# A change to a kernel

A Trainium2 kernel in raw Bass. Each change is traced through the code before it is run; then its result is given, and at the end why.

## The inputs

From the reference program:

~~~python
kernel_name = 'mk_hybrid_d1_jaxref_r8_85aea2'
~~~

The reference program's inputs, by name, type and shape:

~~~text
L0_attn_a_x: float32 [1, 2048, 256]
L0_attn_a_Wq: float32 [256, 256]
L0_attn_a_Wk: float32 [256, 256]
L0_attn_a_Wv: float32 [256, 256]
L0_attn_a_Wo: float32 [256, 256]
L0_attn_a_bo: float32 [256]
L0_attn_b_wq_w: float32 [256, 256]
L0_attn_b_wq_b: float32 [256]
L0_attn_b_wk_w: float32 [256, 256]
L0_attn_b_wk_b: float32 [256]
L0_attn_b_wkl_w: float32 [256, 64]
L0_attn_b_wkl_b: float32 [64]
L0_attn_b_wv_w: float32 [256, 256]
L0_attn_b_wv_b: float32 [256]
L0_attn_b_wvl_w: float32 [256, 64]
L0_attn_b_wvl_b: float32 [64]
L0_attn_b_upk_w: float32 [16, 64, 16]
L0_attn_b_upk_b: float32 [16, 16]
L0_attn_b_upv_w: float32 [16, 64, 16]
L0_attn_b_upv_b: float32 [16, 16]
L0_attn_b_wo_w: float32 [256, 256]
L0_attn_b_wo_b: float32 [256]
L0_ffn_gate_w: float32 [64, 256]
L0_ffn_gu_w: float32 [64, 128, 256]
L0_ffn_dp_w: float32 [64, 256, 64]
L0_ffn_sh_gate_w: float32 [64, 256]
L0_ffn_sh_up_w: float32 [64, 256]
L0_ffn_sh_down_w: float32 [256, 64]
L0_ffn_sh_gate1_w: float32 [1, 256]
~~~

## The kernel

This version passes the check below. Parts that the changes do not touch are left out, as marked.

~~~python
from contextlib import ExitStack
import numpy as np
import concourse.bass as bass
from concourse import mybir
F32 = mybir.dt.float32
F32R = mybir.dt.float32r
BF16 = mybir.dt.bfloat16
F16 = mybir.dt.float16
I32 = mybir.dt.int32
U32 = mybir.dt.uint32
ALU = mybir.AluOpType
ACT = mybir.ActivationFunctionType
AX = mybir.AxisListType
P = 128
S = 2048
E = 256
T = S // P
KC = E // P
QB = 512
NB = S // QB
TPB = QB // P
H = 16
D = E // H
DL = 64
EPS = 1e-5
NEG = -1e30
VLOW = -3e38
Q_PLACES, K_PLACES = (slice(0, 2), slice(2, 3)), (slice(0, 3, 2), slice(1, 2))
TERMS = 3
HALF = P // 2
ROW_BIAS = TERMS * D
ROW_MAX = [ROW_BIAS + 2, ROW_BIAS]
GH = 4
G = H // GH
UP, DOWN = list(range(NB)), list(range(NB))[::-1]
BLOCKS = [(g, b) for g in range(G) for b in (UP if g < G - 1 else DOWN)]
NP = 3
FILL = 256
NSTAGE, NSTAGE_HEAD = (8, 6), 4
NMAX, NPV = 3, 1
NCHUNK = 6
NEXP = 64
EI = 64
TOPK = 8
GC = NEXP + 2
EW = KC * 2 * EI + E // 2
HT = T // 2
HALVES = [range(HT, T), range(HT)]
SLOTS = HT * P * TOPK
NG = SLOTS // P
NBLK = 2 * NG
NPAIR = NBLK // 2
NSHARED = T // 2
PAIRS = 2 * NPAIR
PW = 2 * P
NRING, NOUT, NBUF, NFETCH = 5, 2, 2, 3
GATHERS = 4 * NG
EQ = TOPK // 2
SIDE = 2
PIECES = HT * TOPK // EQ
W_SPLITS = [0, 9, 18, 27, 36, 47, 58, NEXP]
EARLY = 4
TEMPS_FROM = 32
LAST_LOAD = 24
SINGLE = 20
OTHER_FROM = NPAIR // 2
W_COLS = {"q": E, "k": E, "v": E, "kl": 2 * DL, "vl": DL, "upk": E, "upv": E}
W_CHUNKS = {"q": KC, "k": KC, "v": KC, "kl": KC, "vl": KC, "upk": 1, "upv": 1}
W_OFF, NWB = {}, 0
# ... lines 70 to 72 left out
NWA = W_OFF["kl"]
W_ORDER = ["q", "k", "v"]
STAGED = ["Q0", "K0", "Q1", "K1"]
PROJECT = ([("Q0", 1), ("K0", 1), ("V", 2), ("Q1", 1), ("K1", 1)],
           [("KM", 2), ("Q0", 1), ("KL", 1), ("VM", 2), ("K0", 1), ("VL", 1), ("Q1", 1), ("K1", 1), ("V", 2)])
SEQUENCE = ([("turn", 0), ("turn", 1), ("project", 0), ("turn", 2), ("project", 1), ("turn", 3), ("project", 2),
# ... lines 79 to 81 left out
EARLY_STEPS = (10, 14, 16, 17, 19, 20, 26, 30, 32, 33, 35, 36, 61, 62)
EARLY_NORM = 40
AHEAD = 2
WARM = {0: 5, 2: 10, 3: 2}
def bank_items(b):
    full = [(hh, [(p, r, c)]) for r in range(TPB) for c in range(b) for p in range(2) for hh in range(2)]
    diagonal = [(hh, [(0, 1, b), (1, 1, b)]) for hh in range(2)]
    diagonal += [(hh, [(p, 0, b), (p, 2, b)]) for p in range(2) for hh in range(2)]
    diagonal += [(hh, [(p, 3, b)]) for p in range(2) for hh in range(2)]
    return full + diagonal
def chunk_row(r):
    return (0, 2, 1, 3)[r]
def chunk_col(b, r, c):
    return c + (2 if r == 0 else 3) if c < b else NCHUNK - 1 if r == 0 else 0
def part_width(b, r, c):
    return P * (r + 1) if c == b else QB
def core_plan():
    SIGNAL, ROWS_BACK, LOAD, CYCLE = 45, 2600, 12000, 2.3
    WEIGHTS, TURN, CTX, PROJECT = 183, 300, 550, 1600
    HALF_LAST = TPB
    maxima = []
    for number, (g, b) in enumerate(BLOCKS):
# ... lines 104 to 118 left out
    at = [0] * 4
# ... lines 120 to 129 left out
    def width(b, j):
        return QB - P * max(0, j - TPB * b)
# ... lines 132 to 155 left out
    def halves(start, widths):
        at_issue = start
        for hh, n in widths:
            weights = max(at_issue, began[hh])
            began[hh] = max(weights + WEIGHTS, ended[hh] + 8)
            ended[hh] = began[hh] + n / CYCLE
            at_issue = weights + 3
        return at_issue
    def whole(end):
        began[:], ended[:] = [end, end], [end, end]
        return end
    while any(at[k] < len(s) for k, s in enumerate(streams)):
# ... lines 168 to 182 left out
        if kind == "max":
            _, g, b, number = item
            hh, parts = bank_items(b)[number]
            issue = halves(start, [(hh, part_width(b, r, c)) for _, r, c in parts])
            for _, _, c in parts:
# ... lines 188 to 192 left out
            uses += 1
            if number == len(bank_items(b)) - 1:
                dve += 300
                reduced[g, b] = dve + 50
# ... lines 197 to 214 left out
            dve = max(dve, act + 50) + 690
            max_bank_free[uses % NMAX] = dve + 50
            uses += 1
            if item[2] == KC - 1:
                contexts_at["turn", g] = dve + 50
        elif kind == "project":
            issue = pe = whole(start + PROJECT)
            dve = max(dve, pe + SIGNAL) + 690
            max_bank_free[uses % NMAX] = dve + 50
            uses += 1
            dve += 5700 * (item[1] % 2)
        elif kind == "qk":
            _, g, b, j, p, e = item
            n = width(b, j)
            issue = halves(start, [(0, n), (1, n)])
            pe = max(ended)
            free = products[e - NP] if e >= NP else 0
            act = max(act, pe + SIGNAL, free) + 170 + 2 * n * 0.832
            exp_bank_free[scored % 2] = act + 50
            scored += 1
            exps[e, p] = act + 50
            if p == 1 and j >= TPB * b:
                pool = max(pool, act + 50) + 740
                exps[e, p] = pool + 50
            if p == 1 and j == T - 1:
                scored_group[g] = pe
        elif kind == "pv":
            _, g, b, j, e = item
            n = width(b, j)
            pe = whole(start + 136 + 4 * n / CYCLE)
            issue = start + 500
            products[e] = pe + SIGNAL
            if j == TPB * (b + 1) - 1:
                act = max(act, pe + SIGNAL) + 600
                summed[g, b] = pv_bank_free = act + 50
                plan.append(("out", g, b))
    return plan
def down_set(n):
    return 0 if n < SINGLE else n % NBUF
def down_before(n):
    return max(k for k in range(n) if down_set(k) == down_set(n))
def expert_plan():
    LAND, STORED, LOADED, SIGNAL, BEHIND = 2.4, 3.2, 6.0, 0.15, 2.5
    COST = {"gather": 1.27, "turn": 0.35, "gate_up": 0.8, "down": 0.5, "index": 0.65, "table": 0.6, "fetch": 1.15,
            "store": 0.4, "silu": 0.4, "out": 0.61, "gate": 0.88, "other": 0.6, "columns": 3.4, "low": 0.75, "high": 0.95, "index_out": 0.3,
            "places": 2.2, "table_out": 0.5, "rows": 2.2, "shares": 4.0, "weights": 1.4, "combine": 0.5}
    FIRST = {"pool": 0.0, "pe": 10.0, "act": 4.5, "dve": 13.0}
    pairs = range(PAIRS)
    map_steps = [("columns", 1)] + [(part, i) for i in range(HT) for part in ("low", "high")]
    map_steps += [("index_out", 1), ("places", 1), ("table_out", 1)]
    pieces = [("shares", 0)]
    for h in range(2):
        pieces += [("rows", h)] + [("weights", i) for i in range(h * PIECES, (h + 1) * PIECES)]
    streams = [("pool", [("gather", m) for m in range(GATHERS)]),
               ("pe", [("index", i) for i in range(HT)] + [("table", 1)]),
               ("pe", [("turn", m) for m in range(2 * NG)]),
               ("pe", [("down", n) for n in pairs]),
               ("pe", [("gate_up", n) for n in pairs]),
               ("act", [("store", m) for m in range(2 * NG)]),
               ("act", [("silu", n) for n in pairs]),
               ("act", [("out", n) for n in pairs]),
               ("act", [("fetch", n) for n in pairs]),
               ("dve", [("gate", n) for n in pairs]),
               ("dve", [("other", n) for n in pairs if n >= OTHER_FROM]),
               ("dve", [("combine", n) for n in range(2 * NG)]),
               ("dve", map_steps),
               ("dve", pieces)]
    free = dict(FIRST)
    done = {}
    def needs(kind, n):
        if kind == "gather":
            if NG <= n < 2 * NG:
                yield "index_out", 1, 0.0
            elif n >= 2 * NG:
                yield "rows", 1, 0.0
                yield "out", NPAIR * (n // NG - 1) - 1, STORED
            if n >= NRING:
                yield ("turn", n - NRING, 0.0) if n < 2 * NG + NRING else ("combine", n - NRING - 2 * NG, 0.0)
        elif kind == "turn":
            yield "gather", n, LAND
            if n >= NBUF:
                yield "store", n - NBUF, 0.0
        elif kind == "index":
            yield "high", n, 0.0
        elif kind == "table":
            yield "places", 1, 0.0
        elif kind == "gate_up":
            h, j = n // NPAIR, n % NPAIR
            yield "fetch", n, 0.0
            if n >= OTHER_FROM:
                yield "other", n, 0.0
# ... lines 306 to 308 left out
        elif kind == "down":
            yield "gate", n, 0.0
            if n == SINGLE + 1 - SINGLE % 2:
                yield "table_out", 1, 0.0
            elif n:
                yield "out", down_before(n), 0.0
# ... lines 315 to 318 left out
        elif kind == "out":
# ... lines 320 to 322 left out
            if n >= LAST_LOAD + NOUT:
                yield "weights", PIECES - 1, STORED
        elif kind in ("fetch", "other"):
            if n >= NFETCH:
                yield "down", n - NFETCH, 0.0
            if 2 * n + 1 >= W_SPLITS[-2]:
                yield "weights", PIECES - 1, LOADED
                yield "out", LAST_LOAD, LOADED
            if n >= NPAIR:
                yield "table_out", 1, 0.0
        elif kind == "store":
            yield "turn", n, 0.0
            if n >= NG:
                yield "gate_up", n // 2, BEHIND
            if n >= TEMPS_FROM:
                yield "index_out", 1, 0.0
                yield "table_out", 1, 0.0
        elif kind == "gate":
            yield "silu", n, 0.0
# ... lines 342 to 352 left out
    def ready(item):
        wanted = list(needs(*item))
        if any((kind, n) not in done for kind, n, _ in wanted):
            return None
        return max([done[kind, n] + after + SIGNAL for kind, n, after in wanted], default=0.0)
    orders = {engine: [] for engine in FIRST}
    at = [0] * len(streams)
# ... lines 360 to 379 left out
def build(nc, A, parts="afbf"):
# ... lines 381 to 383 left out
    with ctx:
        def sem(name):
            return ctx.enter_context(nc.semaphore(name))
        def tile(name, shape, dt=F32, stack=ctx):
            return stack.enter_context(nc.sbuf_tensor(f"{name}_t", shape, dt))
        exp_banks = [ctx.enter_context(nc.psum_tensor(f"exp_banks{i}", [P, 2, QB], F32)) for i in range(2)]
        late_banks = [ctx.enter_context(nc.psum_tensor(f"late_banks{i}", [P, 2, QB], F32)) for i in range(2)]
        max_banks = [late_banks[i // 2][:, i % 2, :] for i in range(NMAX)]
        pv_banks = [late_banks[1][:, 1, :]]
        BANK = [exp_banks[0][:, 0, :], exp_banks[0][:, 1, :], exp_banks[1][:, 0, :], exp_banks[1][:, 1, :],
                *(bank[:, :] for bank in max_banks + pv_banks)]
        NBANK = len(BANK)
# ... lines 396 to 421 left out
        row_keys = [tile("row_keys0", [P, HT, NEXP], F32, routing)]
        route = [tile("route0", [P, HT, NEXP], F32, routing)]
# ... lines 424 to 450 left out
        core = ExitStack()
# ... lines 452 to 467 left out
        weights = tile("weights", [P, NEXP * EW], F32, moe)
# ... lines 469 to 493 left out
        places = tile("places", [P, 2], F32, temps)
# ... lines 495 to 507 left out
        equal = tile("equal", [P, EQ, NEXP], F32, moe)
# ... lines 509 to 511 left out
        row_top = tile("row_top", [P, T, TOPK], F32, moe)
        rows_of = tile("rows_of", [P, T, TOPK], U32, moe)
        weight8 = row_top
# ... lines 515 to 517 left out
        q_rows = nc.dram_tensor("q_rows", [E, TERMS, S], F32).ap()
        k_rows = nc.dram_tensor("k_rows", [E, TERMS, S], F32).ap()
        slope_parts = nc.dram_tensor("slope_parts", [2, H, S], F32).ap()
        one_rows = nc.dram_tensor("one_rows", [2, S], F32).ap()
        token_rows = [nc.dram_tensor(f"token_rows{f}", [S, E], F32).ap() for f in range(2)]
        expert_rows = [[nc.dram_tensor(f"expert_rows{f}{h}", [NBLK * P, E], F32).ap() for h in range(2)] for f in range(2)]
# ... lines 524 to 590 left out
        row_done = sem("row_done")
        rows_ready = sem("rows_ready")
        weight_step = sem("weight_step")
# ... lines 594 to 614 left out
        WITH_HI = ({"T", "Q0", "Q1", "K0", "K1"}, {"Q0", "Q1", "K0", "K1"})
        BY_SCALAR = {"T", "KM", "VM", "KL", "VL"}
        freed, freed_count = [], {bank_free: 0, bank_eased: 0}
        def count_units(sem_of, count):
            for _ in range(count):
                freed_count[sem_of] += 1
                freed.append((sem_of, freed_count[sem_of]))
# ... lines 622 to 639 left out
        MIDDLE = [2, 3, 0, 1]
        order_of = {phase: UP if not i else MIDDLE if phases[i - 1][0] == "f" else DOWN for i, phase in enumerate(phases)}
        bias_of_col = {"q": 0, "k": 2, "v": 4, "upk": 6, "kl": 8, "vl": 9}
        def wait_freed(engine, u):
            engine.wait_ge(*freed[u])
        def wait_all_freed(engine, u):
            for of in (bank_free, bank_eased):
                if any(sem_of is of for sem_of, _ in freed[0:u]):
                    engine.wait_ge(of, max(count for sem_of, count in freed[0:u] if sem_of is of))
        def weight(part, name, k, cols):
            at = W_OFF[name] + k * W_COLS[name]
            return part[:, at + cols.start:at + cols.stop]
# ... lines 652 to 662 left out
        SQ = len(sq_of)
        def sq_exp(layer, g, b, j, p):
            return layer * SQ + sq_of["qk", g, b, j, p, e_of[0, g, b, j]]
# ... lines 666 to 669 left out
        MU = len(mu_of)
        PV = len(e_of) // 2
        def cut_no(layer, g, b, j):
            return (layer * len(BLOCKS) + BLOCKS.index((g, b))) * TPB + j - TPB * b
        def block_no(layer, g, b):
            return layer * G * NB + BLOCKS.index((g, b))
        FRESH_LOADS, LOADS = (4, 2), (6, 4)
        def map_banks(h):
            return ([BANK[4], BANK[5], BANK[6]], [BANK[0], BANK[1], BANK[7]])[h]
        def turn_bank(m):
            return BANK[4 + m % NBUF][:, 0:E]
        def gate_up_bank(n):
            return BANK[6 + n % NBUF][:, 0:PW]
        def down_bank(n, side):
            return BANK[down_set(n) * 2 + side][:, 0:PW]
        def down_banks(n):
            return exp_banks[down_set(n)][:, :, 0:PW]
        def half_of(n):
            return n // NPAIR, n % NPAIR
        def fetches_of(f, n):
            return f * (PAIRS + OTHER_FROM) + n + min(n, OTHER_FROM)
        def ring_uses(m):
            return m // NRING
        def ring_base(f, slot):
            return f * len(range(slot, GATHERS, NRING))
        def turned(t, part, order=UP):
            return lambda i: t[:, part, i % KC, order[i // KC] * QB:(order[i // KC] + 1) * QB]
        LAT_OF = {"VL": slice(0, DL), "KL": slice(DL, 2 * DL)}
# ... lines 698 to 710 left out
        def bias_col(name, m=0, rows=slice(0, P)):
            return bias_cols[rows, bias_of_col[name] + m:bias_of_col[name] + m + 1]
        def project_bias(layer, name):
            return None if layer == 0 else bias_col("q" if name[0] == "Q" else "upk", int(name[1]))
        block = ctx.enter_context(nc.Block())
        def experts_dma(sp, f, last, store):
            def load_weights(c):
                cols = slice(W_SPLITS[c] * EW, W_SPLITS[c + 1] * EW)
                sp.dma_start(weights[:, cols], A["experts"][:, cols]).then_inc(weights_in[c], 16)
            sp.dma_start(g_raw, A["router"]).then_inc(g_in, 16)
            sp.dma_start(sh_weights, A["experts"][:, NEXP * EW:(NEXP + 1) * EW]).then_inc(shared_in, 16)
# ... lines 722 to 742 left out
            if last:
                for i, b in enumerate(MIDDLE):
                    sp.wait_ge(combined, (f * T + (i + 1) * TPB) * TOPK)
                    store(b)
        @block.sync
        def _(sp):
            def block_of(a, b):
                return a[b * QB:(b + 1) * QB, :].rearrange("(t p) e -> p t e", p=P)
            def load_bias_rows(sp):
                sp.dma_start(bias_rows[:, :, :], A["bias_rows"].rearrange("(a r) e -> a r e", a=1)
                             .broadcast_to([P, 3, E])).then_inc(bias_in, 16)
            def store(b):
                sp.dma_start(block_of(A["out"], b), x[:, b * TPB:(b + 1) * TPB, :]).then_inc(x_out, 16)
# ... lines 756 to 777 left out
                def load_fresh(s):
                    ones_in = one_rows.rearrange("r (o s) -> r o s", o=1).broadcast_to([2, 2, S])
                    for row in (0, HALF):
                        sp.dma_start(Kp[s][row + ROW_MAX[layer]:row + ROW_MAX[layer] + 2, :, :].bitcast(F32), ones_in)\
                            .then_inc(ops_in[s], 16)
                        if layer == 0:
                            sp.dma_start(Qp[s][row + ROW_BIAS:row + ROW_BIAS + 2, :, :].bitcast(F32), ones_in)\
                                .then_inc(ops_in[s], 16)
                def load_group(g, cols, done):
                    s, features = g % 2, slice(GH * D * g, GH * D * (g + 1))
                    for hh in range(2):
                        row = hh * HALF
                        for operand, rows in ((Qp[s], q_rows), (Kp[s], k_rows)):
                            of_half = rows[features, :, cols].rearrange("(p h d) r s -> h (d r) p s", p=2, h=2)[hh]
                            sp.dma_start(operand[row:row + ROW_BIAS, :, cols].bitcast(F32), of_half).then_inc(done, 16)
                        if layer == 0:
                            heads = slice(GH * g + 2 * hh, GH * g + 2 * hh + 2)
                            sp.dma_start(Kp[s][row + ROW_BIAS:row + ROW_BIAS + 2, :, cols].bitcast(F32),
                                         slope_parts[:, heads, cols]).then_inc(done, 16)
# ... lines 797 to 841 left out
        def inverse_std(pool, n, place):
            if n < len(phases):
                b = order_of[phases[n]][place]
                tiles = slice(b * TPB, (b + 1) * TPB)
                pool.wait_ge(aggr_done, n * T + (place + 1) * TPB)
                pool.tensor_scalar(var_eps[:, tiles], mean_var[:, tiles, 1], EPS, None, ALU.add).then_inc(eps_done, 1)
                pool.wait_ge(eps_done, n * NB + place + 1)
                pool.tensor_tensor(rstd[:, tiles], var_eps[:, tiles], minus_half[:, :].broadcast_to([P, TPB]), ALU.pow)\
                    .then_inc(rstd_done, 1)
        def experts_pool(pool, f):
# ... lines 852 to 867 left out
            def shared_sum(n):
                at = f * NSHARED + n
                pool.wait_ge(shared_scaled, 2 * (at + 1))
                tokens = x[:, 2 * n:2 * n + 2, :]
                pool.tensor_tensor(tokens, tokens, outs[:, n % 2, :, :], ALU.add).then_inc(shared_added, 1)
            for n in range(NSHARED):
                at = f * NSHARED + n
                pool.wait_ge(shared_up, 4 * (at + 1))
                if n >= 2:
                    pool.wait_ge(shared_down, at - 1)
                pool.tensor_tensor(inter[:, n % 2, :], ring[:, n % 2, :], ring[:, 2 + n % 2, :], ALU.mult).then_inc(shared_gated, 1)
                if n:
                    shared_sum(n - 1)
# ... lines 881 to 883 left out
            for m in range(GATHERS):
# ... lines 885 to 889 left out
                elif n == 0:
                    pool.wait_ge(rows_ready, 2 * f + h + 1)
                    for i in range(NOUT):
                        pool.wait_ge(outs_out[i], 16 * ((f * 2 * NPAIR + (h + 1) * NPAIR - i + NOUT - 1) // NOUT))
# ... lines 894 to 910 left out
        def _(pool):
# ... lines 912 to 930 left out
            def attention(kind, layer):
# ... lines 932 to 937 left out
                for i, name in enumerate(W_ORDER if layer == 0 else ()):
                    cols = slice(W_OFF[name], W_OFF[name] + W_CHUNKS[name] * W_COLS[name])
                    first = opening and i == 0
                    pool.tensor_tensor(w_hi[:, cols], w_raw[:, cols], ones[:, :].broadcast_to([P, cols.stop - cols.start]),
                                       ALU.mult).then_inc(w_high, 1)
                    if first:
                        inverse_std(pool, 0, 1)
# ... lines 945 to 971 left out
                pool.tensor_tensor(x[:, :, :], x[:, :, :], bias_rows[:, layer:layer + 1, :].broadcast_to([P, T, E]),
                                   ALU.add).then_inc(bias_added, 1)
                place = 0
                for item in plan:
# ... lines 976 to 992 left out
        def experts_act(act, f, keep_turned):
# ... lines 994 to 997 left out
            def shared_scale(n):
                at = f * NSHARED + n
                act.wait_ge(shared_down, at + 1)
                if n == 0:
                    act.wait_ge(soft_step, 9 * f + 2)
                if n >= 2:
                    act.wait_ge(shared_added, at - 1)
                for blk in range(2):
                    t = 2 * n + blk
                    act.activation(outs[:, n % 2, blk, :].rearrange("p (s c) -> p s c", s=2),
                                   exp_banks[1][:, :, blk * P:(blk + 1) * P], ACT.Copy, scale=gate1_inv[:, t:t + 1])\
                        .then_inc(shared_scaled, 1)
# ... lines 1010 to 1021 left out
            for h in range(2):
                act.wait_ge(soft_step, 9 * f + 3 + h)
                act.activation(route[h][:, :, :], route[h][:, :, :], ACT.Exp).then_inc(route_exp, 1)
            act.wait_ge(shared_added, NSHARED * (f + 1))
            fetches, landed = {}, set()
# ... lines 1027 to 1070 left out
            def high_part(u, dst, bias=None, rows=slice(0, P)):
                act.wait_ge(product, u + 1)
                bank = BANK[u % NBANK][rows, :]
                if bias is None:
                    act.activation(dst, bank, ACT.Copy).then_inc(hi_done, 1)
                else:
                    act.activation(dst, bank, ACT.Identity, bias=bias).then_inc(hi_done, 1)
            def plain_part(u, dst, bias=None, rows=slice(0, P)):
                act.wait_ge(product, u + 1)
                bank = BANK[u % NBANK][rows, :]
                if bias is None:
                    act.activation(dst, bank, ACT.Copy).then_inc(bank_eased, 1)
                else:
                    act.activation(dst, bank, ACT.Identity, bias=bias).then_inc(bank_eased, 1)
            def keep_turned(f, place):
                for k in range(KC):
                    u, b = route_turn[f] + KC * place + k, order_of["f", f][place]
                    act.wait_ge(product, u + 1)
                    act.activation(plain_xT[:, k, b * QB:(b + 1) * QB], BANK[u % NBANK], ACT.Copy).then_inc(bank_eased, 1)
# ... lines 1090 to 1154 left out
        def experts_pe(pe, f, turn, router):
# ... lines 1156 to 1159 left out
            def shared_gate_up(n):
                at = f * NSHARED + n
                if n == 0:
                    pe.wait_ge(shared_in, 16 * (f + 1))
                    pe.wait_ge(logits_out, NB * (f + 1))
                if n >= 2:
                    pe.wait_ge(shared_up, 4 * (at - 1))
                for k in range(KC):
                    last = pe.matmul(BANK[n % 2][:, 0:PW], sh_weights[:, k * P:(k + 1) * P], plain_xT[:, k, n * PW:(n + 1) * PW],
                                     start=k == 0, stop=k == KC - 1)
                last.then_inc(shared_product, 1)
            def shared_out(n):
                at = f * NSHARED + n
                pe.wait_ge(shared_gated, at + 1)
                if n:
                    pe.wait_ge(shared_scaled, 2 * at)
                for blk in range(2):
                    for side in range(2):
                        rows = slice(side * EI, (side + 1) * EI)
                        last = pe.matmul(BANK[2 + side][:, blk * P:(blk + 1) * P], inter[rows, n % 2, blk * P:(blk + 1) * P],
                                         sh_weights[rows, KC * P:EW], start=True, stop=True)
                last.then_inc(shared_down, 1)
            def tallies(h):
                misc = map_banks(h)[2]
                pe.wait_ge(mask_done, 2 * f + h + 1)
                tiles = HALVES[h]
                for i, t in enumerate(tiles):
                    last = pe.matmul(misc[0:NEXP, 0:P], mask16[:, t, :], ones16[:, :], start=i == 0, stop=i == HT - 1)
                last.then_inc(tallied, 1)
# ... lines 1189 to 1201 left out
            def bases(h):
                cols_bank, rows_bank, misc = map_banks(h)
                pe.wait_ge(count_step, 5 * (2 * f + h + 1))
                for bank, of in ((cols_bank, tally), (rows_bank, block_rows)):
                    pe.matmul(bank.rearrange("p (t e) -> p t e", t=HT), of[:, :],
                              earlier[:, :].rearrange("p (o e) -> p o e", o=1).broadcast_to([NEXP, HT, NEXP]),
                              start=False, stop=True, skip_group_check=True)
                pe.matmul(misc[:, P:P + NEXP], block_rows[:, :], up_to[:, :], start=True, stop=True)
                pe.matmul(misc[:, P + NEXP:2 * P], spare[:, :], ident[0:NEXP, 0:NEXP], start=True, stop=True)\
                    .then_inc(based, 1)
            def index_tile(h, i, out, first, final):
                g = HT * (2 * f + h) + i
                pe.wait_ge(hot_done, 2 * (g + 1))
                for k in range(TOPK):
                    last = pe.matmul(out, hot[i % 2][:, k // SIDE, 0:P, k % SIDE], hot[i % 2][:, k // SIDE, P:P + NEXP, k % SIDE],
                                     start=first and k == 0, stop=final and k == TOPK - 1, skip_group_check=True)
                last.then_inc(indexed, 1)
            def table_row(h, out):
                pe.wait_ge(place_step, 8 * (2 * f + h + 1))
                pe.matmul(out[0:P // 2, 0:2 * P], ones32[:, 0:P // 2], diagonal[:, :, :].rearrange("p c i -> p (c i)"),
                          start=True, stop=True).then_inc(placed, 1)
# ... lines 1223 to 1304 left out
            def bank_of(u):
                if u >= NBANK:
                    wait_freed(pe, u - NBANK)
                return BANK[u % NBANK]
            def three_passes(out, stationary, moving, chunks, start=True, stop=True):
                order = [(k, a, c) for k in range(chunks) for a, c in ((0, 0), (0, 1), (1, 0))]
                for n, (k, a, c) in enumerate(order):
                    last = pe.matmul(out, stationary(a, k), moving(c, k), start=start and n == 0,
                                     stop=stop and n == len(order) - 1, skip_group_check=not (start and stop))
                return last
            def turn(phase, place, u, source):
                b = order_of[phase][place]
                if phase == ("b", 1):
                    for _ in range(WARM.get(place, 0)):
                        pe.matmul(bank_of(u), ident[:, :], w_raw[:, 0:QB], start=True, stop=True)
                pe.wait_ge(xn_done, T * norm_of[phase] + (place + 1) * TPB)
                for k in range(KC):
                    bank = bank_of(u + k)
                    for t in range(TPB):
                        last = pe.transpose(bank[:, t * P:(t + 1) * P], source[:, b * TPB + t, k * P:(k + 1) * P], ident[:, :])
                    last.then_inc(product, 1)
            def router(f, i):
                b, bank = order_of["f", f][i], BANK[i]
                if i == 0:
                    pe.wait_ge(g_in, 16 * (f + 1))
                wait_freed(pe, route_turn[f] + KC * (i + 1) - 1)
                for t in range(TPB):
                    for k in range(KC):
                        cols = slice((b * TPB + t) * P, (b * TPB + t + 1) * P)
                        last = pe.matmul(bank[:, t * GC:(t + 1) * GC], plain_xT[:, k, cols], g_raw[:, k * GC:(k + 1) * GC],
                                         start=k == 0, stop=k == KC - 1)
                last.then_inc(routed, 1)
            def project_split(place):
                def from_xT(c, k):
                    return xT[:, place % 2, c, k, :]
# ... lines 1340 to 1353 left out
                def feature(bank, w, m, src, width=P):
                    for k in range(KC):
                        last = pe.matmul(bank, weight(w_raw, w, k, slice(m * P, m * P + width)), src[:, k, :],
                                         start=k == 0, stop=k == KC - 1)
                    last.then_inc(product, 1)
# ... lines 1359 to 1386 left out
            def token_pair(bank, pair, stationary, moving, chunks):
                for t in range(2):
                    last = three_passes(bank[:, t * E:(t + 1) * E], lambda a, k: stationary(a, k, 2 * pair + t),
                                        moving, chunks)
                return last
            def max_bank(n):
                if n >= NMAX:
                    pe.wait_ge(max_free, n - NMAX + 1)
                return max_banks[n % NMAX]
# ... lines 1396 to 1409 left out
                def before(s):
                    return sum(FRESH_LOADS[i] + (s + 1) * LOADS[i] for i in range(layer))
# ... lines 1412 to 1510 left out
        def experts_dve(dve, f, statistics, normalise, projection):
            phase = ("f", f)
            def logits_of(i):
                b = order_of[phase][i]
                dve.wait_ge(routed, NB * f + i + 1)
                dve.tensor_copy(logits[:, b * TPB:(b + 1) * TPB, :],
                                BANK[i][:, 0:TPB * GC].rearrange("p (t c) -> p t c", t=TPB)).then_inc(logits_out, 1)
            def top_experts(h):
                for t in HALVES[h]:
                    dve.max(top[:, t, :], logits[:, t, 0:NEXP]).then_inc(top_done, 1)
            def masks(h):
                tiles = slice(HALVES[h].start, HALVES[h].stop)
                dve.wait_ge(top_done, HT * (2 * f + h + 1))
                for t in HALVES[h]:
                    dve.match_replace(out=chosen[:, t, :], in_to_replace=top[:, t, :], in_values=logits[:, t, 0:NEXP],
                                      imm_value=VLOW).then_inc(replaced, 1)
                dve.wait_ge(replaced, HT * (2 * f + h + 1))
                dve.tensor_tensor(mask16[:, tiles, :], chosen[:, tiles, :], logits[:, tiles, 0:NEXP], ALU.not_equal)\
                    .then_inc(mask_done, 1)
            def exponents():
                dve.wait_ge(top_done, HT * (2 * f + 2))
                for h in range(2):
                    tiles = slice(HALVES[h].start, HALVES[h].stop)
                    dve.tensor_tensor(route[h][:, :, :], logits[:, tiles, 0:NEXP],
                                      top[:, tiles, 0:1].broadcast_to([P, HT, NEXP]), ALU.subtract).then_inc(soft_step, 1)
            def counted(h):
                step = 5 * (2 * f + h)
                dve.wait_ge(tallied, 2 * f + h + 1)
                dve.tensor_copy(tally[:, :], map_banks(h)[2][0:NEXP, 0:P]).then_inc(count_step, 1)
                dve.wait_ge(count_step, step + 1)
                dve.tensor_scalar(full[:, :], steps[0:NEXP, :], tally[:, 0:1], None, ALU.is_lt).then_inc(count_step, 1)
                dve.wait_ge(count_step, step + 2)
                dve.tensor_reduce(blocks_col[:, :], full[:, :], AX.X, ALU.add).then_inc(count_step, 1)
                dve.wait_ge(count_step, step + 3)
                dve.tensor_scalar(block_rows[:, :], ones32[0:NEXP, :], blocks_col[:, 0:1], float(P), ALU.mult, ALU.mult)\
                    .then_inc(count_step, 1)
                dve.wait_ge(count_step, step + 4)
                dve.tensor_tensor(spare[:, :], tally[:, :], block_rows[:, :], ALU.subtract).then_inc(count_step, 1)
            def column_keys(h):
                tiles = slice(HALVES[h].start, HALVES[h].stop)
                dve.wait_ge(based, 2 * f + h + 1)
                dve.wait_ge(mask_done, 2 * f + h + 1)
                dve.scalar_tensor_tensor(out=col_keys[:, :, :], in0=map_banks(h)[0].rearrange("p (t e) -> p t e", t=HT),
                                         scalar=1.0, in1=mask16[:, tiles, :], op0=ALU.add, op1=ALU.mult).then_inc(keys_done, 1)
            def columns(h):
                dve.wait_ge(keys_done, 4 * f + 2 * h + 1)
# ... lines 1557 to 1560 left out
                dve.tensor_scalar(col_int[:, 0, :], col_top[:, :, :].rearrange("p t k -> p (t k)"), -1.0, None, ALU.add)\
                    .then_inc(col_step, 1)
                dve.wait_ge(col_step, step + 1)
                dve.tensor_single_scalar(col_int[:, 1, :], col_int[:, 0, :], 7, op=ALU.arith_shift_right).then_inc(col_step, 1)
                dve.tensor_single_scalar(col_int[:, 2, :], col_int[:, 0, :], P - 1, op=ALU.bitwise_and).then_inc(col_step, 1)
                dve.wait_ge(col_step, step + 2)
                dve.tensor_copy(col_split[:, 0, :, :].rearrange("p t k -> p (t k)"), col_int[:, 1, :]).then_inc(col_step, 1)
                dve.wait_ge(col_step, step + 3)
                dve.tensor_copy(col_split[:, 1, :, :].rearrange("p t k -> p (t k)"), col_int[:, 2, :]).then_inc(col_step, 1)
                dve.wait_ge(col_step, step + 5)
            def one_hots(h, i, part):
                n, at = (NEXP, P) if part == 0 else (P, 0)
                every = [P, TOPK // SIDE, n, SIDE]
                return dve.tensor_tensor(hot[i % 2][:, :, at:at + n, :],
                                         columns16[:, 0:n, :].rearrange("p (o c) j -> p o c j", o=1).broadcast_to(every),
                                         col_split[:, part, i, :].rearrange("p (k o j) -> p k o j", o=1, j=SIDE)
                                         .broadcast_to(every), ALU.is_equal)
            def low_hots(h, i):
                g = HT * (2 * f + h) + i
                if g >= 2:
                    dve.wait_ge(indexed, g - 1)
                one_hots(h, i, 1).then_inc(hot_done, 1)
            def high_hots(h, i):
                g, t = HT * (2 * f + h) + i, HALVES[h][i]
                high = hot[i % 2][:, :, P:P + NEXP, :]
                one_hots(h, i, 0).then_inc(hot_step, 1)
                dve.wait_ge(hot_step, g + 1)
                dve.tensor_scalar(high, high, token_ids[:, t:t + 1], None, ALU.mult).then_inc(hot_done, 1)
            def block_table(h, sums):
                step = 8 * (2 * f + h)
                dve.tensor_scalar(past[:, 0, :], sums[:, 0:NEXP], row_starts[:, 0:1], None, ALU.is_le).then_inc(place_step, 1)
                dve.wait_ge(place_step, step + 1)
                dve.tensor_reduce(places[:, 0:1], past[:, 0, :], AX.X, ALU.add).then_inc(place_step, 1)
                dve.tensor_tensor(past[:, 1, :], sums[:, NEXP:2 * NEXP], past[:, 0, :], ALU.mult).then_inc(place_step, 1)
                dve.wait_ge(place_step, step + 3)
                dve.tensor_reduce(places[:, 1:2], past[:, 1, :], AX.X, ALU.add).then_inc(place_step, 1)
                dve.tensor_scalar(places[:, 0:1], places[:, 0:1], float(NEXP - 1), float(EW), ALU.min, ALU.mult)\
                    .then_inc(place_step, 1)
                dve.wait_ge(place_step, step + 4)
                dve.tensor_scalar(places[:, 1:2], places[:, 1:2], row_starts[:, 0:1], float(SLOTS), ALU.add, ALU.min)\
                    .then_inc(place_step, 1)
                for c in range(2):
                    dve.wait_ge(place_step, step + 5 + c)
                    dve.tensor_scalar(diagonal[:, c, :], ident[:, :], places[:, c:c + 1], None, ALU.mult).then_inc(place_step, 1)
            def table_out(h, bank):
                dve.wait_ge(placed, 2 * f + h + 1)
                dve.tensor_copy(table[h], bank[32 * h:32 * h + 1, 0:2 * P]).then_inc(table_ready, 1)
            def place_keys(h):
                tiles = slice(HALVES[h].start, HALVES[h].stop)
                dve.scalar_tensor_tensor(out=row_keys[h][:, :, :], in0=map_banks(h)[1].rearrange("p (t e) -> p t e", t=HT),
                                         scalar=1.0, in1=mask16[:, tiles, :], op0=ALU.add, op1=ALU.mult).then_inc(keys_done, 1)
            def rows(h):
                tiles = slice(HALVES[h].start, HALVES[h].stop)
                dve.wait_ge(keys_done, 4 * f + 2 * h + 2)
                for i, t in enumerate(HALVES[h]):
                    dve.max(row_top[:, t, :], row_keys[h][:, i, :]).then_inc(row_done, 1)
                dve.wait_ge(row_done, HT * (2 * f + h + 1))
                dve.tensor_scalar(rows_of[:, tiles, :], row_top[:, tiles, :], -1.0, None, ALU.add).then_inc(rows_ready, 1)
            def gates():
                dve.wait_ge(route_exp, 3 * f + 1)
                dve.tensor_scalar(gate1[:, :], gate1[:, :], 1.0, None, ALU.add).then_inc(soft_step, 1)
                dve.wait_ge(soft_step, 9 * f + 1)
                dve.reciprocal(gate1_inv[:, :], gate1[:, :]).then_inc(soft_step, 1)
            def shares():
                dve.wait_ge(route_exp, 3 * f + 3)
                for h in range(2):
                    tiles = slice(HALVES[h].start, HALVES[h].stop)
                    dve.tensor_tensor(route[h][:, :, :], route[h][:, :, :], mask16[:, tiles, :], ALU.mult).then_inc(soft_step, 1)
                for h in range(2):
                    tiles = slice(HALVES[h].start, HALVES[h].stop)
                    dve.wait_ge(soft_step, 9 * f + 5 + h)
                    dve.tensor_reduce(route_sum[:, tiles], route[h][:, :, :], AX.X, ALU.add).then_inc(soft_step, 1)
                dve.wait_ge(soft_step, 9 * f + 8)
                dve.reciprocal(route_inv[:, :], route_sum[:, :]).then_inc(soft_step, 1)
                dve.wait_ge(soft_step, 9 * f + 9)
            logits_of(0)
            logits_of(1)
            dve.wait_ge(logits_out, NB * f + 2)
            top_experts(0)
            normalise(("ab"[f], f), BLOCKS[-1][1])
            masks(0)
            logits_of(2)
            logits_of(3)
            dve.wait_ge(logits_out, NB * (f + 1))
            gates()
            dve.wait_ge(consts_set, 4)
            dve.wait_ge(map_set, 9 * (f + 1))
            counted(0)
            top_experts(1)
            masks(1)
            exponents()
            column_keys(0)
            columns(0)
            for i in range(HT):
                low_hots(0, i)
                high_hots(0, i)
                if i == HT // 2:
                    counted(1)
            dve.wait_ge(indexed, HT * (2 * f + 1))
            dve.tensor_copy(index[0][:, :], map_banks(0)[2][:, 2 * P:2 * P + NEXP]).then_inc(index_ready, 1)
            block_table(0, map_banks(0)[2][:, P:2 * P])
            place_keys(0)
            table_out(0, map_banks(0)[2])
            column_keys(1)
            place_keys(1)
            dve.tensor_copy(bounds[:, :], map_banks(1)[2][:, P:2 * P]).then_inc(bounds_ready, 1)
            STEPS = 6 * PIECES + 2
            def weights_of(i):
                h, first = i // PIECES, i % PIECES * EQ
                at, half = first // TOPK, slice(first % TOPK, first % TOPK + EQ)
                t = HALVES[h][at]
                step = STEPS * f + 3 * i + h
                if i:
                    dve.wait_ge(weight_step, step)
                dve.tensor_tensor(equal[:, :, :], row_keys[h][:, at:at + 1, :].broadcast_to([P, EQ, NEXP]),
                                  row_top[:, t, half].rearrange("p (k o) -> p k o", o=1).broadcast_to([P, EQ, NEXP]),
                                  ALU.is_equal).then_inc(weight_step, 1)
                dve.wait_ge(weight_step, step + 1)
                dve.tensor_tensor(equal[:, :, :], equal[:, :, :], route[h][:, at:at + 1, :].broadcast_to([P, EQ, NEXP]), ALU.mult)\
                    .then_inc(weight_step, 1)
                dve.wait_ge(weight_step, step + 2)
                dve.tensor_reduce(weight8[:, t, half], equal[:, :, :], AX.X, ALU.add).then_inc(weight_step, 1)
                if i % PIECES == PIECES - 1:
                    tiles = slice(HALVES[h].start, HALVES[h].stop)
                    dve.wait_ge(weight_step, step + 3)
                    dve.tensor_tensor(weight8[:, tiles, :], weight8[:, tiles, :],
                                      route_inv[:, tiles].rearrange("p (t o) -> p t o", o=1).broadcast_to([P, HT, TOPK]), ALU.mult)\
                        .then_inc(weight_step, 1)
                    dve.wait_ge(weight_step, step + 4)
                    dve.sem_inc(weights_done, 1)
            others = {}
            for kind, n in vector_plan:
                if kind == "columns":
                    columns(n)
                elif kind == "low":
                    low_hots(1, n)
                elif kind == "high":
                    high_hots(1, n)
                elif kind == "index_out":
                    dve.wait_ge(indexed, 2 * HT * (f + 1))
                    dve.tensor_copy(index[1][:, :], BANK[2][:, 0:NEXP]).then_inc(index_ready, 1)
                elif kind == "places":
                    dve.wait_ge(bounds_ready, f + 1)
                    block_table(1, bounds)
                elif kind == "table_out":
                    table_out(1, BANK[3])
                elif kind == "rows":
                    rows(n)
                elif kind == "shares":
                    shares()
                elif kind == "other":
                    h, j = half_of(n)
                    if n == OTHER_FROM:
                        for sem_in in weights_in:
                            dve.wait_ge(sem_in, 16 * (f + 1))
                    if j == 0:
                        dve.wait_ge(table_ready, 2 * f + h + 1)
                    if j % 2 == 0:
                        _, experts = nc.values_load_multi_w_load_instructions(
                            table[h][:, 2 * j:2 * j + 4], engines=(mybir.EngineType.DVE,), min_val=0,
                            max_val=NEXP * EW - EW, skip_runtime_bounds_check_because="clamped where the table is made")
                        others[n], others[n + 1] = experts[1], experts[3]
                    dve.wait_ge(down_done, f * PAIRS + n - NFETCH + 1)
                    dve.tensor_copy(fetched[:, n % NFETCH, 1, :], weights[:, bass.ds(others[n], EW)]).then_inc(fetch_other, 1)
                elif kind == "gate":
                    at = f * PAIRS + n
                    dve.wait_ge(silu_done, at + 1)
                    if n >= 2:
                        dve.wait_ge(down_done, at - 1)
                    elif n == 0:
                        dve.wait_ge(shared_down, NSHARED * (f + 1))
                    up = gate_up_bank(n)[EI:P, :]
                    for side in range(2):
                        dve.tensor_tensor(inter[side * EI:(side + 1) * EI, n % 2, :], up, silu[0:EI, n % 2, :], ALU.mult)\
                            .then_inc(gated, 1)
                elif kind == "weights":
                    weights_of(n)
                elif kind == "combine":
                    h, t, k = n // NG, HALVES[n // NG][n % NG // TOPK], n % TOPK
                    slot, m = (2 * NG + n) % NRING, 2 * NG + n
                    dve.wait_ge(ring_in[slot], 16 * (ring_base(f, slot) + ring_uses(m) + 1))
# ... lines 1742 to 1749 left out
                    if k:
                        dve.wait_ge(combined, f * 2 * NG + n)
                    dve.scalar_tensor_tensor(out=x[:, t, :], in0=ring[:, slot, :], scalar=weight8[:, t, k:k + 1],
                                             in1=x[:, t, :], op0=ALU.mult, op1=ALU.add).then_inc(combined, 1)
                    if n % (TPB * TOPK) == TPB * TOPK - 1:
                        dve.wait_ge(combined, f * 2 * NG + n + 1)
                        statistics(phase, t // TPB)
# ... lines 1757 to 1762 left out
        def _(dve):
            def statistics(phase, b):
                n = norm_of.get(phase, -1) + 1
                if n < len(phases):
                    place = order_of[phases[n]].index(b)
                    for t in range(b * TPB, (b + 1) * TPB):
                        dve.bn_stats(stats[:, t, :], x[:, t, :]).then_inc(stats_done, 1)
                    for i in range(TPB):
                        dve.wait_ge(stats_done, n * T + place * TPB + i + 1)
                        dve.bn_aggr(mean_var[:, b * TPB + i, :], stats[:, b * TPB + i, :]).then_inc(aggr_done, 1)
            def normalise(phase, b):
                n = norm_of.get(phase, -1) + 1
                if n < len(phases):
                    dve.wait_ge(rstd_done, n * NB + order_of[phases[n]].index(b) + 1)
                    xn = xn_route if phases[n][0] == "f" else xn_project
                    for t in range(b * TPB, (b + 1) * TPB):
                        dve.tensor_scalar(xn[:, t, :], x[:, t, :], mean_var[:, t, 0:1], rstd[:, t:t + 1],
                                          ALU.subtract, ALU.mult).then_inc(xn_done, 1)
            def low_part(u, hi_no, lo, hi, bias=None, rows=slice(0, P)):
                dve.wait_ge(hi_done, hi_no + 1)
                bank = BANK[u % NBANK][rows, :]
                if bias is None:
                    dve.tensor_tensor(lo, bank, hi.bitcast(F32), ALU.subtract).then_inc(bank_free, 1)
                else:
                    dve.scalar_tensor_tensor(out=lo, in0=bank, scalar=bias, in1=hi.bitcast(F32),
                                             op0=ALU.add, op1=ALU.subtract).then_inc(bank_free, 1)
            def project_steps(layer):
                for step, place in SEQUENCE[layer]:
# ... lines 1791 to 1817 left out
            def attention(kind, layer, projection):
# ... lines 1819 to 1826 left out
                for item in plan:
                    if item[0] == "max":
# ... lines 1829 to 1852 left out
                        if number == len(bank_items(b)) - 1:
# ... lines 1854 to 1859 left out
                            dve.tensor_reduce(neg_max[:, slot, :, :].rearrange("q h (u l) -> q h u l", l=2), rows,
                                              AX.X, ALU.max, negate=True).then_inc(neg_done, 1)
                    elif item[0] == "turn":
                        _, g, b = item
# ... lines 1864 to 1873 left out
                    elif item[0] == "ctx":
# ... lines 1875 to 1885 left out
                        dve.tensor_tensor(out.rearrange("p t (h d) -> p t h d", h=GH),
                                          bank[:, :, 0:D].rearrange("p (t h) d -> p t h d", h=GH),
                                          inv.broadcast_to([P, TPB, GH, D]), ALU.mult).then_inc(max_free, 1)
                        if (g, b) == BLOCKS[-1]:
                            dve.wait_ge(max_free, layer * MU + mu_of["project", TPB - 1] + 1)
# ... lines 1891 to 1929 left out
_INPUTS = ("x", "w_a", "w_a_post", "w_b", "w_b_post", "bias_cols", "bias_rows", "slopes", "router", "experts")
def lay_out(L):
    def chunks(w):
        return w.reshape(KC, P, -1).transpose(1, 0, 2).reshape(P, -1)
    def top(w):
        return np.concatenate([w, np.zeros_like(w)], 0)
    def bottom(w):
        return np.concatenate([np.zeros_like(w), w], 0)
# ... lines 1938 to 1959 left out
def kernel(**inputs):
# ... lines 1961 to 1965 left out
    for name in _INPUTS:
        array = np.ascontiguousarray(laid[name])
        arrays[f"in_{name}"] = array
        aps[name] = nc.dram_tensor(f"in_{name}", array.shape, mybir.dt.from_np(array.dtype), kind="ExternalInput").ap()
    aps["out"] = nc.dram_tensor("result", (S, E), F32, kind="ExternalOutput").ap()
# ... lines 1971 to 1974 left out
~~~

## The check

Each version is built for the chip and then run in the instruction-level simulator with its race detector on. The run must end, and the outputs must be finite and agree with the reference within bounds. A version can fail by a data race, a semaphore race, a deadlock, NaN or inf, wrong values, a read of memory that it has not written, or a refusal by the build. The simulator fills memory that was never written with NaN and refuses most reads of bytes that still belong to an earlier tile.

## Change 1, to the kernel above

~~~diff
--- before.py
+++ after.py
@@ -257,7 +257,7 @@
     LAND, STORED, LOADED, SIGNAL, BEHIND = 2.4, 3.2, 6.0, 0.15, 2.5
     COST = {"gather": 1.27, "turn": 0.35, "gate_up": 0.8, "down": 0.5, "index": 0.65, "table": 0.6, "fetch": 1.15,
             "store": 0.4, "silu": 0.4, "out": 0.61, "gate": 0.88, "other": 0.6, "columns": 3.4, "low": 0.75, "high": 0.95, "index_out": 0.3,
-            "places": 2.2, "table_out": 0.5, "rows": 2.2, "shares": 4.0, "weights": 1.4, "combine": 0.5}
+            "places": 2.2, "table_out": 0.5, "rows": 2.2, "shares": 4.0, "weights": 0.9, "combine": 0.5}
     FIRST = {"pool": 0.0, "pe": 10.0, "act": 4.5, "dve": 13.0}
     pairs = range(PAIRS)
     map_steps = [("columns", 1)] + [(part, i) for i in range(HT) for part in ("low", "high")]
@@ -1664,29 +1664,27 @@
             column_keys(1)
             place_keys(1)
             dve.tensor_copy(bounds[:, :], map_banks(1)[2][:, P:2 * P]).then_inc(bounds_ready, 1)
-            STEPS = 6 * PIECES + 2
+            STEPS = 2 * HT * TOPK + 2
             def weights_of(i):
                 h, first = i // PIECES, i % PIECES * EQ
-                at, half = first // TOPK, slice(first % TOPK, first % TOPK + EQ)
-                t = HALVES[h][at]
-                step = STEPS * f + 3 * i + h
-                if i:
-                    dve.wait_ge(weight_step, step)
-                dve.tensor_tensor(equal[:, :, :], row_keys[h][:, at:at + 1, :].broadcast_to([P, EQ, NEXP]),
-                                  row_top[:, t, half].rearrange("p (k o) -> p k o", o=1).broadcast_to([P, EQ, NEXP]),
-                                  ALU.is_equal).then_inc(weight_step, 1)
-                dve.wait_ge(weight_step, step + 1)
-                dve.tensor_tensor(equal[:, :, :], equal[:, :, :], route[h][:, at:at + 1, :].broadcast_to([P, EQ, NEXP]), ALU.mult)\
-                    .then_inc(weight_step, 1)
-                dve.wait_ge(weight_step, step + 2)
-                dve.tensor_reduce(weight8[:, t, half], equal[:, :, :], AX.X, ALU.add).then_inc(weight_step, 1)
+                at, t = first // TOPK, HALVES[h][first // TOPK]
+                if first == 0:
+                    dve.wait_ge(rows_ready, 2 * f + h + 1)
+                for k in range(first % TOPK, first % TOPK + EQ):
+                    number = STEPS * f + i * EQ + k % EQ + h
+                    if number >= EQ:
+                        dve.wait_ge(weight_step, number - EQ + 1)
+                    dve.scalar_tensor_tensor(out=equal[:, k % EQ, :], in0=row_keys[h][:, at, :], scalar=row_top[:, t, k:k + 1],
+                                             in1=route[h][:, at, :], op0=ALU.is_equal, op1=ALU.mult,
+                                             accum_out=weight8[:, t, k:k + 1]).then_inc(weight_step, 1)
                 if i % PIECES == PIECES - 1:
                     tiles = slice(HALVES[h].start, HALVES[h].stop)
-                    dve.wait_ge(weight_step, step + 3)
+                    step = STEPS * f + (h + 1) * HT * TOPK + h
+                    dve.wait_ge(weight_step, step)
                     dve.tensor_tensor(weight8[:, tiles, :], weight8[:, tiles, :],
                                       route_inv[:, tiles].rearrange("p (t o) -> p t o", o=1).broadcast_to([P, HT, TOPK]), ALU.mult)\
                         .then_inc(weight_step, 1)
-                    dve.wait_ge(weight_step, step + 4)
+                    dve.wait_ge(weight_step, step + 1)
                     dve.sem_inc(weights_done, 1)
             others = {}
             for kind, n in vector_plan:
~~~

### Trace

1. The diff, in order.
   - `COST["weights"]` goes from 1.4 to 0.9. This feeds `expert_plan`, which orders the streams on each engine.
   - `STEPS` goes from `6 * PIECES + 2` to `2 * HT * TOPK + 2`, the number of `weight_step` increments per expert phase.
   - `half` goes, as do the three calls per piece (`is_equal`, `mult`, `tensor_reduce`) and their waits on `weight_step`.
   - A wait on `rows_ready` is added at `first == 0`.
   - Four `scalar_tensor_tensor` calls per piece are added. Each writes `equal[:, k % EQ, :]` and, through `accum_out`, `weight8[:, t, k:k + 1]`. Each waits `number - EQ + 1` on `weight_step`.
   - The final scaling by `route_inv` has new wait values.

2. Constants. T = 16, HT = 8, TOPK = 8, EQ = 4, so `PIECES = HT * TOPK // EQ` = 16. The new `STEPS` is 2·64+2 = 130. Each half issues 16 pieces of 4 calls, 64 increments, plus one scaling increment, 65. Two halves give 130, which equals `STEPS`.

3. Does `number` equal the count of increments made before the call?
   - f = 0, i = 0: `first` = 0, k runs 0..3, h = 0, and number is 0, 1, 2, 3. None waits on `weight_step`.
   - i = 1: first = 4, k runs 4..7, k % 4 is 0..3, number 4..7. Number 4 waits for 1, so call 0 is complete.
   - i = 15: first = 60, first % 8 = 4, number 60..63. Then `step` = 0+64+0 = 64; the scaling waits for 64, makes 65, and the next wait is 65.
   - i = 16, h = 1: first = 0, number = 64+0+1 = 65, which is the number of increments so far.
   - i = 31: number = 124+3+1 = 128, so 129 increments after it. `step` = 128+1 = 129, the scaling makes 130, and 130 is awaited.
   - f = 1, i = 0: number = 130, waiting for 127, already passed.
   
   Every target is reachable from increments earlier in the same program order, so no wait in this block can hang.

4. Indices. At i = 1, `at` = 4 // 8 = 0 and t = `HALVES[0][0]` = 8, k 4..7. At i = 15, `at` = 60 // 8 = 7, t = 15. At i = 16, `at` = 0, t = 0. Every (t, k) pair is covered once, and `at` indexes the half-sized `row_keys[h]` and `route[h]` as the removed code did.

5. Is a slot of `equal` overwritten while its earlier write is unfinished? Call `number` writes slot k % 4. Its previous writer is four calls earlier within a half, and the wait of `number - 3` asks for exactly that call. At the turn of halves, number 65 writes slot 0, last written by call 60; the scaling's waits for 64 and 65 already cover it. Nothing printed reads `equal` any more, so between these calls its only hazard is this write after write, and it is ordered.

6. `weight8 = row_top`, one buffer under two names. Does a call destroy a key that another call needs? Call k reads `row_top[:, t, k:k + 1]` as scalar and writes only that same column. Calls in flight together use columns k, k+1, k+2, k+3, all different. Within one call, the Trainium skill describes an accumulator output on the Vector engine as two instructions, the main one and then an accumulator read that writes it out. The key is therefore consumed by the main part before the sum lands.

7. Who else reads `row_top` before it is overwritten? `rows(h)` issues `dve.tensor_scalar(rows_of[:, tiles, :], row_top[:, tiles, :], -1.0, ...).then_inc(rows_ready, 1)`. The removed code wrote `weight8` two waits later than the comparison; the new code writes in its first call. The Trainium skill warns that Vector program order alone does not make data visible without a semaphore. The new `dve.wait_ge(rows_ready, 2 * f + h + 1)` sits at `first == 0` of each half. `rows(h)` adds one per half, so for f = 0 the targets are 1 and 2, for f = 1 they are 3 and 4. The `pieces` list places `("rows", h)` ahead of that half's weights in one stream, so the wait is fed. Conversely, `rows(1)` writes only tiles 0..7 while half 0's results lie in 8..15.

8. Inputs. `rows(h)` waits `row_done`, hence the keys are complete, and waits `keys_done` at `4 * f + 2 * h + 2`, which covers `row_keys[h]`. `shares` comes first in `pieces` and ends with `dve.wait_ge(soft_step, 9 * f + 9)`: two from `gates`, two from `exponents`, two products, two reductions, one reciprocal make nine. Both `route[h]` and `route_inv` are therefore final.

9. Legality. `out`, `in0` and `in1` are [128, 64] fp32 in SBUF, `scalar` and `accum_out` are [128, 1] fp32. All start at partition 0, so the two-input quadrant hazard does not arise. The operand `equal[:, k % EQ, :]` is contiguous, and no PSUM is involved. fp32 keys up to a few thousand compare exactly.

10. Values. `(row_keys == key) * route` leaves one nonzero element per call, since the chosen slots have distinct positive places. The result is right if the accumulator adds along the free dimension. If it combined by `op1`, the product would be zero. The Trainium skill describes the accumulator as a fused per-partition one for reductions and does not say which operation this instruction uses. Addition is the usual sense, and a sum of one nonzero and 63 zeros equals what `tensor_reduce` with add gave.

11. Consumers. `weights_done` is still raised once per half, after a wait on the scaling. Its scaling reads all of `weight8[:, tiles, :]` after 64 or 129 (plus 130·f), so no accumulation is in flight. The waits of `combine` on it are in left-out lines. `STEPS` is local to `experts_dve`, and no printed line elsewhere waits on `weight_step`.

12. Plan order. The cost change can move weights pieces relative to `gate`, `other` and `combine`. The printed `ready` returns None until every prerequisite has been placed, so an item is placed only after what it needs; the item list and stream orders are unchanged. Runtime waits use item numbers, not predicted times. Parts of `needs` and the chooser are left out, so a dependency that is not modelled cannot be excluded, but nothing printed shows one.

13. Weighing. No count, slot or key ordering fails. The riskiest new access is the early overwrite of `row_top` through `accum_out`; the `rows_ready` wait closes it against `rows_of`, and disjoint columns close it between calls. What remains is the accumulator's operation and the unseen plan. The forecast is a pass.

Verdict before the run: it passes the check (chance of passing: 83 in 100).

### Result

The version passed the check. It also gave the right result on a Trainium2 chip.

## Why change 1 passed

A near version failed with a data race:

~~~text
RaceCondition: Single-core race (core 0)
WRITE(row_top_t) without proper synchronization with prior op READ(row_top_t) which is DVE instruction #1050, but this WRITE is only synchronized with DVE instructions through #1049.
Prior Instruction I-33103 : DVE TensorScalarPtr wait:S[row_done]>=16 out=[dt.uint32@rows_of_t_set:[[128, 128], [1, 64]]] in=[dt.float32@row_top_t_set:[[128, 128], [1, 64]], -1] op0=AluOpType.add reverse0=False op1=AluOpType.bypass reverse1=False apply_transpose=False is_tensor_scalar_addr=False is_scalar_tensor_tensor=False is_tensor_tensor_scan=False negate_second_output=False  update:S[rows_ready]++1
[cut]
~~~

From that version to this one:

~~~diff
--- before.py
+++ after.py
@@ -1669,4 +1669,6 @@
                 h, first = i // PIECES, i % PIECES * EQ
                 at, t = first // TOPK, HALVES[h][first // TOPK]
+                if first == 0:
+                    dve.wait_ge(rows_ready, 2 * f + h + 1)
                 for k in range(first % TOPK, first % TOPK + EQ):
                     number = STEPS * f + i * EQ + k % EQ + h
~~~

The easiest place to break was `weight8 = row_top`: the new call's `accum_out=weight8[:, t, k:k + 1]` writes the bytes that `rows(h)` reads to make `rows_of`. The near version lacked `dve.wait_ge(rows_ready, 2 * f + h + 1)`. Its message names the read, I-33103, DVE instruction #1050, and says the write to `row_top_t` is synchronized only through #1049.

That read's `wait:S[row_done]>=16` fits `HT * (2 * f + h + 1)` with f = 0, h = 1. In that half the first call has `number` 65 and waits only for 62, which the scaling's waits for 64 and 65 had already passed, so nothing covered the read. The added line waits for `rows_ready` 2, which that read raises. Later half starts wait for 3 and 4.

The old code was protected by waiting for its own `is_equal` call, issued after the read, and then for the multiplication, before `tensor_reduce` wrote `weight8`. The rule is the message's: Vector program order alone does not order this write after the earlier read.

Between calls, columns differ, slots of `equal` are guarded by `number - EQ + 1`, and the scaling waits for all 64 calls of its half.

The trace in hindsight. Step 7 decided it: it named the `rows_of` read, the early overwrite and the added wait, which is what the near version's message shows. Steps 3 and 5 recount correctly: `number` 65 after the first scaling, 128 at the last call, 130 for the next phase.

One step is false. Step 9 says "keys up to a few thousand"; `SLOTS` is 8·128·8 = 8192 distinct places, so keys reach at least 8192, still exact in fp32.

Step 10 guessed that the accumulator adds; the correct values, on a chip too, agree with that. Step 12 rested on left-out planner lines; the run shows that this plan ends.

To carry over. When a fused Vector call with an accumulator output replaces separate steps and writes in place over an aliased buffer, check that a wait still covers every earlier reader of that buffer, since the removed intermediate waits may have been what ordered it.
